# First full kernel for the pre-norm GNN layer: layernorm and node projection, a pipelined edge loop with gather, filter network, in-tile duplicate merging and scatter-add, then the output network

A Trainium2 kernel in raw Bass, reviewed for correctness before it was run.

## The reference

~~~python
import numpy as np
import jax
import jax.numpy as jnp
def _softmax(x, axis=-1):
    return jax.nn.softmax(x, axis=axis)
def _gelu(x):
    return jax.nn.gelu(x, approximate=True)
def _silu(x):
    return jax.nn.silu(x)
def _sigmoid(x):
    return jax.nn.sigmoid(x)
def _layernorm(x, axis=-1, eps=1e-05):
    m = jnp.mean(x, axis=axis, keepdims=True)
    v = jnp.var(x, axis=axis, keepdims=True)
    return (x - m) / jnp.sqrt(v + eps)
def _scatter_add(tgt, idx, src, axis=0):
    return tgt.at[idx].add(src)
def _segment_sum(src, seg, n):
    return jax.ops.segment_sum(src, seg, n)
kernel_name = 'mk_gnn_preln_d1_gnn_r8_4bba0d'
def setup_inputs(seed: int=0):
    np.random.seed(seed)
    _w = jnp.asarray
    def _rec_inputs():
        import jax
        import jax.numpy as jnp
        _gk = jax.random.key(seed)
        x = -0.000202 + 1 * jax.random.normal(jax.random.fold_in(_gk, 1), (12500, 128), jnp.float32)
        src = jax.random.randint(jax.random.fold_in(_gk, 2), (400000,), 0, 12500, jnp.int32)
        dst = jnp.minimum((12500 * jax.random.uniform(jax.random.fold_in(_gk, 3), (400000,)) ** 2.0).astype(jnp.int32), 99999)
        _o = jnp.argsort(dst, stable=True)
        src = src[_o]
        dst = dst[_o]
        edge_attr_20 = jax.random.uniform(jax.random.fold_in(_gk, 12), (400000, 20), jnp.float32, 0.0, 1)
        edge_weight = jax.random.uniform(jax.random.fold_in(_gk, 13), (400000,), jnp.float32, 0.0, 0.999998)
        return (x, src, dst, edge_attr_20, edge_weight)
    x, src, dst, edge_attr_20, edge_weight = _rec_inputs()
    def _L0_gnn_setup():
        import jax, jax.numpy as jnp
        import numpy as np
        from jax.scipy.special import erf
        N_NODES = 6250
        N_EDGES = 100000
        N_BASIS = 128
        N_RBF = 20
        N_FILT = 128
        def smu(x, alpha=0.01, mu=2.5):
            return ((1 + alpha) * x + (1 - alpha) * x * erf(mu * (1 - alpha) * x)) / 2
        key = jax.random.key(seed)
        ks = jax.random.split(key, 16)
        x = jax.random.normal(ks[0], (N_NODES, N_BASIS), dtype=jnp.float32)
        f_ij = jax.random.uniform(ks[1], (N_EDGES, N_RBF), dtype=jnp.float32)
        rcut_ij = jax.random.uniform(ks[2], (N_EDGES,), dtype=jnp.float32)
        idx_i = jnp.sort(jax.random.randint(ks[3], (N_EDGES,), 0, N_NODES))
        idx_j = jax.random.randint(ks[4], (N_EDGES,), 0, N_NODES)
        s = lambda n: 1.0 / np.sqrt(n)
        W_in2f = jax.random.normal(ks[5], (N_FILT, N_BASIS), dtype=jnp.float32) * s(N_BASIS)
        W_f1 = jax.random.normal(ks[6], (N_FILT, N_RBF), dtype=jnp.float32) * s(N_RBF)
        b_f1 = jnp.zeros((N_FILT,), jnp.float32)
        W_f2 = jax.random.normal(ks[7], (N_FILT, N_FILT), dtype=jnp.float32) * s(N_FILT)
        b_f2 = jnp.zeros((N_FILT,), jnp.float32)
        W_o1 = jax.random.normal(ks[8], (N_BASIS, N_FILT), dtype=jnp.float32) * s(N_FILT)
        b_o1 = jnp.zeros((N_BASIS,), jnp.float32)
        W_o2 = jax.random.normal(ks[9], (N_BASIS, N_BASIS), dtype=jnp.float32) * s(N_BASIS)
        b_o2 = jnp.zeros((N_BASIS,), jnp.float32)
        return dict(x=x, f_ij=f_ij, rcut_ij=rcut_ij, idx_i=idx_i, idx_j=idx_j, W_in2f=W_in2f, W_f1=W_f1, b_f1=b_f1, W_f2=W_f2, b_f2=b_f2, W_o1=W_o1, b_o1=b_o1, W_o2=W_o2, b_o2=b_o2)
    _L0_gnn_all = _L0_gnn_setup()
    _L0_gnn_in = {k: v for k, v in _L0_gnn_all.items() if k in ('W_in2f', 'W_f1', 'b_f1', 'W_f2', 'b_f2', 'W_o1', 'b_o1', 'W_o2', 'b_o2')}
    del _L0_gnn_all
    return {'x': x, 'src': src, 'dst': dst, 'edge_attr_20': edge_attr_20, 'edge_weight': edge_weight, 'L0_gnn_W_in2f': _L0_gnn_in['W_in2f'], 'L0_gnn_W_f1': _L0_gnn_in['W_f1'], 'L0_gnn_b_f1': _L0_gnn_in['b_f1'], 'L0_gnn_W_f2': _L0_gnn_in['W_f2'], 'L0_gnn_b_f2': _L0_gnn_in['b_f2'], 'L0_gnn_W_o1': _L0_gnn_in['W_o1'], 'L0_gnn_b_o1': _L0_gnn_in['b_o1'], 'L0_gnn_W_o2': _L0_gnn_in['W_o2'], 'L0_gnn_b_o2': _L0_gnn_in['b_o2']}
def reference(x, src, dst, edge_attr_20, edge_weight, L0_gnn_W_in2f, L0_gnn_W_f1, L0_gnn_b_f1, L0_gnn_W_f2, L0_gnn_b_f2, L0_gnn_W_o1, L0_gnn_b_o1, L0_gnn_W_o2, L0_gnn_b_o2):
    import jax
    import jax.numpy as jnp
    def _L0_gnn_ref(x, f_ij, rcut_ij, idx_i, idx_j, W_in2f, W_f1, b_f1, W_f2, b_f2, W_o1, b_o1, W_o2, b_o2):
        import jax, jax.numpy as jnp
        import numpy as np
        from jax.scipy.special import erf
        N_NODES = 6250
        N_EDGES = 100000
        N_BASIS = 128
        N_RBF = 20
        N_FILT = 128
        def smu(x, alpha=0.01, mu=2.5):
            return ((1 + alpha) * x + (1 - alpha) * x * erf(mu * (1 - alpha) * x)) / 2
        h = x @ W_in2f.T
        Wij = smu(f_ij @ W_f1.T + b_f1) @ W_f2.T + b_f2
        Wij = Wij * rcut_ij[:, None]
        x_ij = h[idx_j] * Wij
        agg = jax.ops.segment_sum(x_ij, idx_i, num_segments=h.shape[0])
        out = smu(agg @ W_o1.T + b_o1) @ W_o2.T + b_o2
        return out
    h = jnp.maximum(_layernorm(x, axis=-1), 0.0)
    x = x + _L0_gnn_ref(h, edge_attr_20, edge_weight, src, dst, L0_gnn_W_in2f, L0_gnn_W_f1, L0_gnn_b_f1, L0_gnn_W_f2, L0_gnn_b_f2, L0_gnn_W_o1, L0_gnn_b_o1, L0_gnn_W_o2, L0_gnn_b_o2)
    return x
_drawn_inputs = setup_inputs
def setup_inputs(seed=0):
    import zlib
    import numpy as np
    out = dict(_drawn_inputs(seed))
    spreads = {'L0_gnn_b_f1': (0.0, 0.1),
     'L0_gnn_b_f2': (0.0, 0.1),
     'L0_gnn_b_o1': (0.0, 0.1),
     'L0_gnn_b_o2': (0.0, 0.1)}
    factors = {}
    for name, (base, spread) in spreads.items():
        noise = np.random.default_rng([zlib.crc32(name.encode()), seed]).standard_normal(out[name].shape)
        drawn = base * np.exp(spread * noise) if base else spread * noise
        out[name] = jnp.asarray(drawn.astype(out[name].dtype))
    for name, factor in factors.items():
        out[name] = (out[name] * factor).astype(out[name].dtype)
    return out
~~~

## The kernel

A first version; none has passed the check yet.

The kernel normalises and projects the nodes into a DRAM table. It then streams 512-edge units through a software pipeline spread over all five engines: filter MLP, gathered rows times filter, merging of edges that share a source within a 128-edge tile, and accumulate-scatter. Merging multiplies by an equality matrix. A second product with power-of-two weights finds the first lane of each source, and the other lanes are redirected to spare rows so that indices within one DMA are unique. Eight sum tables let eight scatters be in flight, and a last pass adds the tables and runs the output MLP with the residual. All ordering uses hand-counted semaphores.

~~~python
import numpy as np
import concourse.bass as bass
from concourse import mybir
from contextlib import ExitStack
F32, BF16, I32 = mybir.dt.float32, mybir.dt.bfloat16, mybir.dt.int32
ALU = mybir.AluOpType
ACT = mybir.ActivationFunctionType
LANES = 128
TILES_U = 4
UNIT = LANES * TILES_U
UNITS_P = 2
PAIR = UNIT * UNITS_P
TILES_P = TILES_U * UNITS_P
BODY = 4
TABLES = TILES_P
NODE_P = 125
NODE_G = 4
SMU_C = 1.01 / 0.99
SMU_W = 0.99 / 2
SMU_S = 2.5 * 0.99
EPS = 1e-5
class Count:
    def __init__(self, base, per_iter=0, i=None):
        self.base, self.per_iter, self.i = base, per_iter, i
    def value(self, times=1, plus=0):
        fixed = self.base * times + plus
        return fixed if self.i is None else self.i * (self.per_iter * times) + fixed
def wait_for(eng, sem, at, times=1, plus=0):
    v = at.value(times, plus)
    if at.i is None and v <= 0:
        return
    eng.wait_ge(sem, v)
def build(nc, n_nodes, n_edges, F, R, t):
    n_units = n_edges // UNIT
    n_pairs = n_units // UNITS_P
    n_tiles = n_edges // LANES
    n_iter = n_units // BODY
    node_tiles = n_nodes // NODE_P
    node_groups = node_tiles // NODE_G
    rows = n_nodes + LANES
    h_table = nc.dram_tensor("h_table", [n_nodes, F], F32, kind="Internal")
    tables = [nc.dram_tensor(f"sum_table{k}", [rows, F], F32, kind="Internal") for k in range(TABLES)]
    ctx = ExitStack()
    with ctx:
        def sb(name, shape, dt=F32):
            return ctx.enter_context(nc.sbuf_tensor(name, shape, dt))
        def ps(name, shape, dt=F32):
            return ctx.enter_context(nc.psum_tensor(name, shape, dt))
        def sem(name):
            return ctx.enter_context(nc.semaphore(name))
        ident = sb("ident", [LANES, LANES])
        ones_bf = sb("ones_bf", [LANES, LANES], BF16)
        zero_rows = sb("zero_rows", [LANES, 2 * F])
        tie_weight = sb("tie_weight", [LANES, 1])
        tie_limit = sb("tie_limit", [LANES, 1])
        lane = sb("lane", [LANES, 1])
        eps = sb("eps", [LANES, 1])
        w_in = sb("w_in", [F, F])
        w_f1 = sb("w_f1", [LANES, F])
        w_f2 = sb("w_f2", [F, F])
        w_o1 = sb("w_o1", [F, F])
        w_o2 = sb("w_o2", [F, F])
        b_o1 = sb("b_o1", [F, 1])
        b_o1s = sb("b_o1s", [F, 1])
        b_o2 = sb("b_o2", [LANES, F])
        b_f2 = sb("b_f2", [1, 3, F])
        b_f2_part = sb("b_f2_part", [1, 3, F], BF16)
        b_f2_rows = sb("b_f2_rows", [LANES, TILES_U, F], BF16)
        x_all = sb("x_all", [NODE_P, node_tiles, F])
        mean_var = sb("mean_var", [NODE_P, node_tiles, 2])
        stats = sb("stats", [NODE_P, node_tiles, 6])
        rstd = sb("rstd", [NODE_P, node_tiles])
        shift = sb("shift", [NODE_P, node_tiles])
        hn = sb("hn", [NODE_P, 2, NODE_G, F])
        hT = sb("hT", [F, 2, NODE_G, NODE_P])
        h_out = sb("h_out", [NODE_P, 2, NODE_G, F])
        src_i = sb("src_i", [LANES, n_tiles], I32)
        dst_i = sb("dst_i", [LANES, n_tiles + TILES_P], I32)
        META = 3
        meta = sb("meta", [LANES, META, n_tiles])
        meta_p = sb("meta_p", [LANES, 2, META, TILES_P])
        dst_p = sb("dst_p", [LANES, 2, TILES_P], I32)
        attr = sb("attr", [LANES, 2, PAIR])
        src_bc = sb("src_bc", [LANES, 2, PAIR], I32)
        hg = sb("hg", [LANES, 2, TILES_P, F])
        y_sb = sb("y_sb", [LANES, 2, TILES_P, F])
        row_idx = sb("row_idx", [LANES, 2, TILES_P], I32)
        erf = sb("erf", [F, 2, UNIT])
        act1 = sb("act1", [F, 2, UNIT])
        same = sb("same", [LANES, 2, TILES_U, LANES])
        msg = sb("msg", [LANES, 2, TILES_U, F])
        redirect = sb("redirect", [LANES, TILES_U])
        p_z = [ps(f"p_z{v}", [LANES, UNIT]) for v in range(2)]
        p_w = [ps(f"p_w{v}", [LANES, TILES_U, F]) for v in range(2)]
        p_y = [ps(f"p_y{v}", [LANES, TILES_U, F]) for v in range(2)]
        p_tie = ps("p_tie", [LANES, 2, TILES_U])
        s_ld = sem("s_ld")
        s_meta = sem("s_meta")
        s_zero = sem("s_zero")
        s_pool = sem("s_pool")
        s_dve = sem("s_dve")
        s_bf2 = sem("s_bf2")
        s_act = sem("s_act")
        s_hn, s_hT, s_hTs, s_hm, s_ho = (sem(n) for n in ("s_hn", "s_hT", "s_hTs", "s_hm", "s_ho"))
        s_hst = [sem(f"s_hst{b}") for b in range(2)]
        s_a_done = sem("s_a_done")
        s_attr = [sem(f"s_attr{q}") for q in range(2)]
        s_srcbc = [sem(f"s_srcbc{q}") for q in range(2)]
        s_hg = [sem(f"s_hg{q}") for q in range(2)]
        s_scat = [sem(f"s_scat{k}") for k in range(TABLES)]
        s_z, s_erf, s_smu, s_w, s_msg, s_same, s_y, s_ysb, s_idx, s_rot = (
            sem(n) for n in ("s_z", "s_erf", "s_smu", "s_w", "s_msg", "s_same", "s_y", "s_ysb", "s_idx", "s_rot"))
        s_dst = sem("s_dst")
        s_metap = sem("s_metap")
        s_red = sem("s_red")
        s_tab = [sem(f"s_tab{b}") for b in range(2)]
        s_ot = [sem(f"s_ot{b}") for b in range(2)]
        s_sum, s_aT, s_aTs, s_u, s_oe, s_os, s_om, s_of, s_ub, s_acc = (
            sem(n) for n in ("s_sum", "s_aT", "s_aTs", "s_u", "s_oe", "s_os", "s_om", "s_of", "s_ub", "s_acc"))
        N_LD = 10
        x_view = t["x"].rearrange("(p n) f -> p n f", p=NODE_P)
        h_view = h_table[:, :].rearrange("(p n) f -> p n f", p=NODE_P)
        out_view = t["out"].rearrange("(p n) f -> p n f", p=NODE_P)
        tab_view = [tb[0:n_nodes, :].rearrange("(p n) f -> p n f", p=NODE_P) for tb in tables]
        tab_in = [hg, y_sb]
        block = ctx.enter_context(nc.Block())
        @block.sync
        def _(sp):
            sp.dma_start(x_all[:, :, :], x_view).then_inc(s_ld, 16)
            for dst, src in ((w_in[:, :], t["w_inT"]), (w_f2[:, :], t["w_f2T"]),
                             (w_o1[:, :], t["w_o1T"]), (w_o2[:, :], t["w_o2T"]),
                             (b_o1[:, :], t["b_o1"]), (b_f2[0:1, 0, :], t["b_f2"]),
                             (b_o2[:, :], t["b_o2"].partition_broadcast(LANES))):
                sp.dma_start(dst, src).then_inc(s_ld, 16)
            sp.wait_ge(s_pool, 1)
            sp.dma_start(w_f1[0:R, :], t["w_f1T"]).then_inc(s_ld, 16)
            sp.dma_start(w_f1[R:R + 1, :], t["b_f1"]).then_inc(s_ld, 16)
            sp.dma_start(src_i[:, :], t["src_col"]).then_inc(s_meta, 16)
            sp.dma_start(dst_i[:, 0:n_tiles], t["dst_col"]).then_inc(s_meta, 16)
            sp.dma_start(meta[:, 2, :], t["weight_col"]).then_inc(s_meta, 16)
            sp.wait_ge(s_dve, 3)
            for part in range(3):
                for k in range(TILES_U):
                    sp.dma_start(b_f2_rows[part:part + 1, k, :], b_f2_part[0:1, part, :]).then_inc(s_bf2, 16)
            with sp.Fori(0, node_groups) as g:
                sp.wait_ge(s_ho, g + 1)
                sp.dma_start(h_view[:, bass.ds(g * NODE_G, NODE_G), :],
                             h_out[:, 0, :, :]).then_inc(s_hst[0], 16)
                sp.wait_ge(s_hst[0], (g + 1) * 16)
                sp.sem_inc(s_a_done, 1)
            def load_pair(p, q):
                wait_for(sp, s_z, p, 2, -2)
                sp.dma_start(attr[0:R, q, :], t["attrT"][:, bass.ds(p.value() * PAIR, PAIR)]).then_inc(s_attr[q], 16)
                wait_for(sp, s_same, p, 2, -2)
                sp.dma_start(src_bc[:, q, :],
                             t["src"][:, bass.ds(p.value() * PAIR, PAIR)].partition_broadcast(LANES)).then_inc(s_srcbc[q], 16)
            sp.wait_ge(s_pool, 2)
            for q in range(2):
                load_pair(Count(q), q)
            with sp.Fori(1, n_iter) as i:
                for q in range(2):
                    load_pair(Count(q, 2, i), q)
            with sp.Fori(0, node_groups) as g:
                sp.wait_ge(s_of, g + 1)
                sp.dma_start(out_view[:, bass.ds(g * NODE_G, NODE_G), :], h_out[:, 0, :, :]).then_inc(s_ot[0], 16)
                sp.wait_ge(s_ot[0], (g + 1) * 16)
                sp.sem_inc(s_acc, 1)
        @block.gpsimd
        def _(pool):
            pool.memset(w_f1[:, :], 0.0).then_inc(s_pool, 1)
            pool.memset(attr[:, :, :], 1.0).then_inc(s_pool, 1)
            pool.memset(zero_rows[:, :], 0.0)
            pool.memset(ones_bf[:, :], 1.0)
            pool.memset(eps[:, :], EPS)
            pool.memset(b_f2_rows[:, :, :], 0.0)
            pool.iota(lane[:, :], pattern=[[0, 1]], base=0, channel_multiplier=1,
                      allow_small_or_imprecise_dtypes=True)
            pool.memset(dst_i[:, n_tiles:], 0)
            pool.memset(ident[:, :], 0.0).then_inc(s_pool, 1)
            pool.wait_ge(s_pool, 3)
            pool.affine_select(out=ident[:, :], in_=ident[:, :], compare_op=ALU.not_equal, fill=1.0, base=0,
                               pattern=[[-1, LANES]], channel_multiplier=1).then_inc(s_pool, 1)
            pool.wait_ge(s_pool, 4)
            for k, tb in enumerate(tables):
                whole = rows // (2 * LANES)
                flat = tb[0:whole * 2 * LANES, :].rearrange("(n p two) f -> p n (two f)", p=LANES, two=2)
                pool.dma_start(flat, zero_rows[:, :].unsqueeze(1).to_broadcast([LANES, whole, 2 * F])).then_inc(s_zero, 16)
                left = rows - whole * 2 * LANES
                if left:
                    pool.dma_start(tb[whole * 2 * LANES:rows, :], zero_rows[0:left, 0:F]).then_inc(s_zero, 16)
            pool.wait_ge(s_zero, 16 * TABLES * (2 if rows % (2 * LANES) else 1))
            pool.wait_ge(s_a_done, node_groups)
            def gather(p, q):
                wait_for(pool, s_dst, p, 1, 1)
                for k in range(TILES_P):
                    pool.wait_ge(s_pool, 4)
                    pool.indirect_dma_start(out=hg[:, q, k, :], out_offset=None, in_=h_table[:, :],
                                            in_offset=bass.IndirectOffsetOnAxis(ap=dst_p[:, q, k:k + 1], axis=0),
                                            ).then_inc(s_hg[q], 16)
            def scatter(p, q):
                for v in range(UNITS_P):
                    wait_for(pool, s_idx, p, 2, v + 1)
                    wait_for(pool, s_ysb, p, 2, v + 1)
                    for k in range(v * TILES_U, (v + 1) * TILES_U):
                        wait_for(pool, s_scat[k], p, 16)
                        pool.wait_ge(s_pool, 4)
                        pool.indirect_dma_start(out=tables[k][:, :],
                                                out_offset=bass.IndirectOffsetOnAxis(ap=row_idx[:, q, k:k + 1], axis=0),
                                                in_=y_sb[:, q, k, :], in_offset=None,
                                                compute_op=ALU.add).then_inc(s_scat[k], 16)
                    pool.sem_inc(s_rot, 1)
            gather(Count(0), 0)
            gather(Count(1), 1)
            scatter(Count(0), 0)
            with pool.Fori(1, n_iter) as i:
                gather(Count(0, 2, i), 0)
                scatter(Count(-1, 2, i), 1)
                gather(Count(1, 2, i), 1)
                scatter(Count(0, 2, i), 0)
            scatter(Count(n_pairs - 1), 1)
            for k in range(TABLES):
                pool.wait_ge(s_scat[k], 16 * n_pairs)
            with pool.Fori(0, node_groups) as g:
                pool.wait_ge(s_sum, g)
                for k in range(TABLES):
                    pool.dma_start(tab_in[k // 4][0:NODE_P, (k // 2) % 2, (k % 2) * 4:(k % 2) * 4 + 4, :],
                                   tab_view[k][:, bass.ds(g * NODE_G, NODE_G), :]).then_inc(s_tab[0], 16)
        @block.scalar
        def _(act):
            act.wait_ge(s_dve, 4)
            act.wait_ge(s_pool, 4)
            act.activation(rstd[:, :], mean_var[:, :, 1], ACT.Sqrt, bias=eps[0:NODE_P, :]).then_inc(s_act, 1)
            act.wait_ge(s_dve, 6)
            with act.Fori(0, node_groups) as g:
                act.wait_ge(s_hT, g)
                for k in range(NODE_G):
                    last = act.activation(hn[:, 0, k, :], x_all[:, bass.ds(g * NODE_G + k, 1), :].rearrange("p a f -> p (a f)"),
                                          ACT.Relu, bias=shift[:, bass.ds(g * NODE_G + k, 1)],
                                          scale=rstd[:, bass.ds(g * NODE_G + k, 1)])
                last.then_inc(s_hn, 1)
                act.wait_ge(s_hm, g + 1)
                act.wait_ge(s_a_done, g)
                act.copy(h_out[:, 0, :, :], p_w[0][0:NODE_P, :, :]).then_inc(s_ho, 1)
            def erf_of(n, v):
                wait_for(act, s_z, n, 1, 1)
                wait_for(act, s_smu, n, 1, -1)
                act.activation(erf[:, v, :], p_z[v][:, :], ACT.Erf, scale=SMU_S).then_inc(s_erf, 1)
            def rows_out(n, q, v):
                wait_for(act, s_y, n, 1, 1)
                wait_for(act, s_rot, n, 1, -1)
                act.copy(y_sb[:, q, v * TILES_U:(v + 1) * TILES_U, :], p_y[v][:, :, :]).then_inc(s_ysb, 1)
            def step(n, c, do_erf=True):
                if do_erf:
                    erf_of(n, c % 2)
                if n.i is not None or n.base >= 2:
                    rows_out(Count(n.base - 2, n.per_iter, n.i), ((c - 2) // 2) % 2, c % 2)
            for c in range(BODY):
                step(Count(c), c)
            with act.Fori(1, n_iter) as i:
                for c in range(BODY):
                    step(Count(c, BODY, i), c)
            for c in range(2):
                step(Count(n_units + c), c, do_erf=False)
            with act.Fori(0, node_groups) as g:
                act.wait_ge(s_u, g + 1)
                act.activation(erf[:, 0, 0:NODE_G * NODE_P], p_z[1][:, 0:NODE_G * NODE_P], ACT.Erf,
                               scale=SMU_S, bias=b_o1s[:, :]).then_inc(s_oe, 1)
        @block.vector
        def _(dve):
            dve.wait_ge(s_ld, 16 * N_LD)
            dve.wait_ge(s_pool, 4)
            dve.tensor_copy(b_f2_part[0:1, 0, :], b_f2[0:1, 0, :]).then_inc(s_dve, 1)
            dve.wait_ge(s_dve, 1)
            dve.tensor_tensor(b_f2[0:1, 1, :], b_f2[0:1, 0, :], b_f2_part[0:1, 0, :], ALU.subtract).then_inc(s_red, 1)
            dve.wait_ge(s_red, 1)
            dve.tensor_copy(b_f2_part[0:1, 1, :], b_f2[0:1, 1, :]).then_inc(s_dve, 1)
            dve.wait_ge(s_dve, 2)
            dve.tensor_tensor(b_f2[0:1, 2, :], b_f2[0:1, 1, :], b_f2_part[0:1, 1, :], ALU.subtract).then_inc(s_red, 1)
            dve.wait_ge(s_red, 2)
            dve.tensor_copy(b_f2_part[0:1, 2, :], b_f2[0:1, 2, :]).then_inc(s_dve, 1)
            for n in range(node_tiles):
                last = dve.bn_stats(stats[:, n, :], x_all[:, n, :])
            last.then_inc(s_red, 1)
            dve.wait_ge(s_red, 3)
            for n in range(node_tiles):
                last = dve.bn_aggr(mean_var[:, n, :], stats[:, n, :])
            last.then_inc(s_dve, 1)
            dve.wait_ge(s_act, 1)
            dve.reciprocal(rstd[:, :], rstd[:, :]).then_inc(s_dve, 1)
            dve.wait_ge(s_dve, 5)
            dve.scalar_tensor_tensor(shift[:, :], mean_var[:, :, 0], -1.0, rstd[:, :], ALU.mult, ALU.mult).then_inc(s_dve, 1)
            dve.tensor_scalar(w_f2[:, :], w_f2[:, :], SMU_W, None, ALU.mult)
            dve.tensor_scalar(w_o2[:, :], w_o2[:, :], SMU_W, None, ALU.mult)
            dve.tensor_scalar(b_o1s[:, :], b_o1[:, :], SMU_S, None, ALU.mult)
            dve.tensor_scalar(tie_limit[:, :].bitcast(I32), lane[:, :], -1.0, 190.0, ALU.mult, ALU.add).then_inc(s_red, 1)
            dve.wait_ge(s_red, 4)
            dve.tensor_scalar(tie_weight[:, :].bitcast(I32), tie_limit[:, :].bitcast(I32), 23, None,
                              ALU.logical_shift_left).then_inc(s_red, 1)
            dve.wait_ge(s_red, 5)
            dve.tensor_scalar(tie_limit[:, :], tie_weight[:, :], 2.5, None, ALU.mult)
            dve.tensor_scalar(lane[:, :], lane[:, :], float(n_nodes), None, ALU.add).then_inc(s_red, 1)
            dve.wait_ge(s_red, 6)
            dve.wait_ge(s_meta, 48)
            dve.tensor_copy(meta[:, 0, :], src_i[:, :])
            dve.tensor_scalar(meta[:, 1, :], src_i[:, :], -1.0, lane[:, :], ALU.mult, ALU.add).then_inc(s_dve, 1)
            dve.wait_ge(s_dve, 7)
            with dve.Fori(0, node_groups) as g:
                dve.wait_ge(s_hT, g + 1)
                dve.wait_ge(s_hm, g)
                dve.tensor_copy(hT[:, 0, :, :], p_y[0][:, :, 0:NODE_P]).then_inc(s_hTs, 1)
            dve.wait_ge(s_ho, node_groups)
            dve.tensor_tensor(x_all[:, :, :], x_all[:, :, :],
                              b_o2[0:NODE_P, :].unsqueeze(1).to_broadcast([NODE_P, node_tiles, F]), ALU.add)
            def pair_meta(p, q):
                dve.tensor_copy(meta_p[:, q, :, :], meta[:, :, bass.ds(p.value() * TILES_P, TILES_P)]).then_inc(s_metap, 1)
                wait_for(dve, s_metap, p, 1, 1)
            def pair_dst(p, q):
                dve.tensor_copy(dst_p[:, q, :], dst_i[:, bass.ds(p.value() * TILES_P, TILES_P)]).then_inc(s_dst, 1)
            def same_source(n, p, q, v):
                cols = slice(v * TILES_U, (v + 1) * TILES_U)
                if v == 0:
                    wait_for(dve, s_srcbc[q], Count(p.base // 2, p.per_iter // 2, p.i), 16, 16)
                wait_for(dve, s_y, n, 1, -1)
                dve.tensor_tensor(same[:, v, :, :],
                                  src_bc[:, q, v * UNIT:(v + 1) * UNIT].rearrange("p (k e) -> p k e", k=TILES_U),
                                  meta_p[:, q, 0, cols].unsqueeze(2).to_broadcast([LANES, TILES_U, LANES]),
                                  ALU.is_equal).then_inc(s_same, 1)
            def smu(n, v):
                wait_for(dve, s_erf, n, 1, 1)
                wait_for(dve, s_w, n, 1, -1)
                dve.scalar_tensor_tensor(act1[:, v, :], erf[:, v, :], SMU_C, p_z[v][:, :], ALU.add, ALU.mult).then_inc(s_smu, 1)
            def message(n, p, q, v):
                wait_for(dve, s_w, n, 1, 1)
                if v == 0:
                    wait_for(dve, s_hg[q], Count(p.base // 2, p.per_iter // 2, p.i), 16 * TILES_P, 16 * TILES_P)
                wait_for(dve, s_y, n, 1, -1)
                for k in range(TILES_U):
                    kk = v * TILES_U + k
                    last = dve.scalar_tensor_tensor(msg[:, v, k, :], p_w[v][:, k, :], meta_p[:, q, 2, kk:kk + 1],
                                                    hg[:, q, kk, :], ALU.mult, ALU.mult)
                last.then_inc(s_msg, 1)
            def row_numbers(n, q, v):
                cols = slice(v * TILES_U, (v + 1) * TILES_U)
                wait_for(dve, s_y, n, 1, 1)
                wait_for(dve, s_rot, n, 1, -1)
                dve.scalar_tensor_tensor(redirect[:, :], p_tie[:, v, :], tie_limit[:, :], meta_p[:, q, 1, cols],
                                         ALU.is_gt, ALU.mult).then_inc(s_red, 1)
                wait_for(dve, s_red, n, 1, 7)
                dve.tensor_tensor(row_idx[:, q, cols], redirect[:, :], meta_p[:, q, 0, cols], ALU.add).then_inc(s_idx, 1)
            def step(i, c, base, new=True):
                def unit(back):
                    return Count(base + c - back, BODY if i is not None else 0, i)
                def pair(back):
                    return Count((base + c - back) // 2, 2 if i is not None else 0, i)
                q0, q1, q2 = ((c - b) // 2 % 2 for b in range(3))
                v0, v1, v2 = ((c - b) % 2 for b in range(3))
                if new and c % 2 == 0:
                    pair_meta(pair(0), q0)
                if new:
                    same_source(unit(0), pair(0), q0, v0)
                    smu(unit(0), v0)
                if i is not None or 1 <= base + c <= n_units:
                    message(unit(1), pair(1), q1, v1)
                if new and c % 2 == 0 and not (i is None and base + c + 2 >= n_units):
                    pair_dst(pair(-2), (q0 + 1) % 2)
                if i is not None or base + c >= 2:
                    row_numbers(unit(2), q2, v2)
            dve.tensor_copy(dst_p[:, 0, :], dst_i[:, 0:TILES_P]).then_inc(s_dst, 1)
            for c in range(BODY):
                step(None, c, 0)
            with dve.Fori(1, n_iter) as i:
                for c in range(BODY):
                    step(i, c, 0)
            for c in range(2):
                step(None, c, n_units, new=False)
            acc = msg[0:NODE_P, 0, :, :]
            act1n = act1[:, 0, 0:NODE_G * NODE_P]
            zb = act1[:, 1, 0:NODE_G * NODE_P]
            with dve.Fori(0, node_groups) as g:
                dve.wait_ge(s_tab[0], (g + 1) * (16 * TABLES))
                dve.wait_ge(s_aT, g)
                for k in range(1, TABLES):
                    prev = tab_in[0][0:NODE_P, 0, 0:4, :] if k == 1 else acc
                    ins = dve.tensor_tensor(acc, prev, tab_in[k // 4][0:NODE_P, (k // 2) % 2, (k % 2) * 4:(k % 2) * 4 + 4, :], ALU.add)
                    ins.then_inc(s_ub, 1)
                    dve.wait_ge(s_ub, g * (TABLES - 1) + k)
                dve.sem_inc(s_sum, 1)
                dve.wait_ge(s_aT, g + 1)
                dve.wait_ge(s_u, g)
                dve.tensor_copy(hT[:, 0, :, :], p_y[0][:, :, 0:NODE_P]).then_inc(s_aTs, 1)
                dve.wait_ge(s_oe, g + 1)
                dve.tensor_scalar(zb, p_z[1][:, 0:NODE_G * NODE_P], b_o1[:, :], None, ALU.add).then_inc(s_oe, 0) if False else \
                    dve.tensor_scalar(zb, p_z[1][:, 0:NODE_G * NODE_P], b_o1[:, :], None, ALU.add).then_inc(s_red, 1)
                dve.wait_ge(s_red, g + (6 + n_units + 1))
                dve.wait_ge(s_om, g)
                dve.scalar_tensor_tensor(act1n, erf[:, 0, 0:NODE_G * NODE_P], SMU_C, zb, ALU.add, ALU.mult).then_inc(s_os, 1)
                dve.wait_ge(s_om, g + 1)
                dve.wait_ge(s_acc, g)
                dve.tensor_tensor(h_out[:, 0, :, :], p_w[0][0:NODE_P, :, :], x_all[:, bass.ds(g * NODE_G, NODE_G), :],
                                  ALU.add).then_inc(s_of, 1)
        @block.tensor
        def _(pe):
            pe.wait_ge(s_ld, 16 * N_LD)
            pe.wait_ge(s_pool, 4)
            with pe.Fori(0, node_groups) as g:
                pe.wait_ge(s_hn, g + 1)
                pe.wait_ge(s_hTs, g)
                for k in range(NODE_G):
                    last = pe.transpose(p_y[0][:, k, 0:NODE_P], hn[:, 0, k, :], ident[0:NODE_P, 0:NODE_P])
                last.then_inc(s_hT, 1)
                pe.wait_ge(s_hTs, g + 1)
                pe.wait_ge(s_ho, g)
                for k in range(NODE_G):
                    last = pe.matmul(p_w[0][0:NODE_P, k, :], hT[:, 0, k, :], w_in[:, :], start=True, stop=True)
                last.then_inc(s_hm, 1)
            pe.wait_ge(s_hTs, node_groups)
            pe.wait_ge(s_ho, node_groups)
            pe.wait_ge(s_dve, 7)
            pe.wait_ge(s_bf2, 16 * 3 * TILES_U)
            def filter1(n, p, q, v):
                if v == 0:
                    wait_for(pe, s_attr[q], Count(p.base // 2, p.per_iter // 2, p.i), 16, 16)
                wait_for(pe, s_smu, n, 1, -1)
                pe.matmul(p_z[v][:, :], w_f1[:, :], attr[:, q, v * UNIT:(v + 1) * UNIT], start=True, stop=True).then_inc(s_z, 1)
            def filter2(n, v):
                wait_for(pe, s_smu, n, 1, 1)
                wait_for(pe, s_msg, n, 1, -1)
                pe.matmul(p_w[v][:, :, :], ones_bf[:, :], b_f2_rows[:, :, :], start=True, stop=False)
                for k in range(TILES_U):
                    last = pe.matmul(p_w[v][:, k, :], act1[:, v, k * LANES:(k + 1) * LANES], w_f2[:, :],
                                     start=False, stop=(k == TILES_U - 1))
                last.then_inc(s_w, 1)
            def sum_same(n, v):
                wait_for(pe, s_msg, n, 1, 1)
                wait_for(pe, s_same, n, 1, 1)
                wait_for(pe, s_idx, n, 1, -1)
                wait_for(pe, s_ysb, n, 1, -1)
                for k in range(TILES_U):
                    pe.matmul(p_tie[:, v, k:k + 1], same[:, v, k, :], tie_weight[:, :], start=True, stop=True)
                    last = pe.matmul(p_y[v][:, k, :], same[:, v, k, :], msg[:, v, k, :], start=True, stop=True)
                last.then_inc(s_y, 1)
            def step(i, c, base, new=True):
                def unit(back):
                    return Count(base + c - back, BODY if i is not None else 0, i)
                if new:
                    filter1(unit(0), Count((base + c) // 2, 2 if i is not None else 0, i), c // 2 % 2, c % 2)
                if i is not None or 1 <= base + c <= n_units:
                    filter2(unit(1), (c - 1) % 2)
                if i is not None or base + c >= 2:
                    sum_same(unit(2), c % 2)
            for c in range(BODY):
                step(None, c, 0)
            with pe.Fori(1, n_iter) as i:
                for c in range(BODY):
                    step(i, c, 0)
            for c in range(2):
                step(None, c, n_units, new=False)
            pe.wait_ge(s_ysb, n_units)
            with pe.Fori(0, node_groups) as g:
                pe.wait_ge(s_sum, g + 1)
                pe.wait_ge(s_aTs, g)
                for k in range(NODE_G):
                    last = pe.transpose(p_y[0][:, k, 0:NODE_P], msg[0:NODE_P, 0, k, :], ident[0:NODE_P, 0:NODE_P])
                last.then_inc(s_aT, 1)
                pe.wait_ge(s_aTs, g + 1)
                pe.wait_ge(s_os, g)
                pe.matmul(p_z[1][:, 0:NODE_G * NODE_P], w_o1[:, :], hT[:, 0, :, :], start=True, stop=True).then_inc(s_u, 1)
                pe.wait_ge(s_os, g + 1)
                pe.wait_ge(s_of, g)
                for k in range(NODE_G):
                    last = pe.matmul(p_w[0][0:NODE_P, k, :], act1[:, 0, k * NODE_P:(k + 1) * NODE_P], w_o2[:, :],
                                     start=True, stop=True)
                last.then_inc(s_om, 1)
def kernel(**inputs):
    import concourse.bacc as bacc
    from concourse.bass_utils import run_bass_kernel_spmd as run
    x = np.asarray(inputs["x"])
    n_nodes, F = x.shape
    attr = np.asarray(inputs["edge_attr_20"])
    n_edges, R = attr.shape
    padded = -(-n_edges // (BODY * UNIT)) * (BODY * UNIT)
    def pad(a):
        out = np.zeros((padded,) + a.shape[1:], a.dtype)
        out[:n_edges] = a
        return out
    def col(a):
        return np.ascontiguousarray(pad(np.asarray(a)).reshape(-1, LANES).T)
    g = {k[len("L0_gnn_"):]: np.asarray(v) for k, v in inputs.items() if k.startswith("L0_gnn_")}
    arrays = {
        "x": np.ascontiguousarray(x),
        "attrT": np.ascontiguousarray(pad(attr).T),
        "src": pad(np.asarray(inputs["src"])).reshape(1, -1),
        "src_col": col(inputs["src"]),
        "dst_col": col(inputs["dst"]),
        "weight_col": col(inputs["edge_weight"]),
        "w_inT": np.ascontiguousarray(g["W_in2f"].T),
        "w_f1T": np.ascontiguousarray(g["W_f1"].T),
        "w_f2T": np.ascontiguousarray(g["W_f2"].T),
        "w_o1T": np.ascontiguousarray(g["W_o1"].T),
        "w_o2T": np.ascontiguousarray(g["W_o2"].T),
        "b_f1": g["b_f1"].reshape(1, F),
        "b_f2": g["b_f2"].reshape(1, F),
        "b_o1": g["b_o1"].reshape(F, 1),
        "b_o2": g["b_o2"].reshape(1, F),
    }
    nc = bacc.Bacc("TRN2", target_bir_lowering=False, num_devices=1)
    t = {k: nc.dram_tensor(f"in_{k}", a.shape, mybir.dt.from_np(a.dtype), kind="ExternalInput").ap()
         for k, a in arrays.items()}
    t["out"] = nc.dram_tensor("out", (n_nodes, F), F32, kind="ExternalOutput").ap()
    build(nc, n_nodes, padded, F, R, t)
    r = run(nc, [{f"in_{k}": a for k, a in arrays.items()}], core_ids=[0])
    return r.results[0]["out"]
~~~

## The check

The check is the build for the chip, then a run in the instruction-level simulator with its race detector on. The run must end, and the outputs must be finite and agree with the reference within bounds. The ways it can end:

A. it passes
B. a data race: two accesses to the same memory (SBUF, PSUM or DRAM) that nothing orders, a PSUM bank conflict among them
C. a semaphore race: a wait that different increments can meet, or an increment or clear that is not ordered with a wait and can change what the wait sees
D. deadlock or hang: instructions wait on each other for ever, whether the build finds the cycle, the simulator stops, or the run times out
E. NaN or inf turns up in an output or on the way
F. wrong values: finite, but they differ from the reference by more than the check allows
G. a read of memory that was never written or still holds another tile's data, or an access out of bounds
H. the build refuses the kernel: no space, an operand or instruction that the hardware rules do not allow, or a check of the builder such as low-precision accumulation
I. the chip stops the program with an error

## The review, before the run

Sizes: 401408 padded edges give 784 units, 392 pairs, 3136 tiles and 196 iterations. There are 25 node groups. SBUF comes to about 184 KiB per partition, under the roughly 208 KiB usable. PSUM uses seven banks: two each for `p_z`, `p_w` and `p_y`, and one for `p_tie`.

**Least trusted: `p_tie = ps("p_tie", [LANES, 2, TILES_U])`.**
- The tensor is 32 bytes per partition, so both `v` halves lie in one bank. `p_y`, `p_w` and `p_z` have one bank per `v`.
- `sum_same(n)` on PE writes half `n%2`. `row_numbers(n-1)` on DVE reads the other half, over the same 128 partitions.
- PE waits for `s_msg >= n+1`, `s_same >= n+1`, `s_idx >= n-1` and `s_ysb >= n-1`. The `s_idx` wait covers `row_numbers` only up to unit n-2, which protects the same half and not the bank.
- DVE step n+1 runs `message(n)`, sometimes `pair_dst`, then `row_numbers(n-1)`. The increment that releases `sum_same(n)` therefore comes just before the DVE read of `p_tie`.
- `row_numbers(n-1)` waits for `s_y >= n` and `s_rot >= n-2`. Neither orders it against `sum_same(n)`.
- Example with n=3: PE needs `s_idx >= 2` (units 0 and 1). DVE then reads `p_tie[:, 0, :]` for unit 2 while PE writes `p_tie[:, 1, k:k+1]`.
- The Trainium skill's page "PSUM — Partial Sum Buffer" says two engines on one bank and quadrant collide even at disjoint columns, and that hardware does not arbitrate. Both sides start off the same event, so real overlap is likely as well as missing order.

**Other buffers, found ordered**
- `p_z[v]`: `filter1(n)` waits `s_smu >= n-1`, and `smu` follows `s_erf`, so both readers are done.
- `p_w[v]`: waits `s_msg >= n-1`. `p_y[v]`: waits `s_ysb >= n-1`. Their two halves are in separate banks.
- `act1`, `erf`, `same`, `msg`: guarded by `s_w`, `s_smu`, `s_y` and `s_y`, each two units back.
- `hg` and `dst_p`: `pair_dst(m+1)` follows the last message of pair m-1, so a gather cannot overwrite live rows. The extra copy for pair 392 reads the zeroed tail of `dst_i`.
- `y_sb` and `row_idx`: `s_rot` counts issues. However, unit n-2 is issued only after `s_scat[k]` shows pair p-2 finished, which covers unit n-4.
- `attr` and `src_bc`: reload waits `2p-2` on `s_z` and `s_same`.
- `h_table` and zeroed tables: Pool waits `s_a_done` 25 and `s_zero` 256.
- Phase A and the last phase process one group at a time, with `h_out`, `hT`, `acc` and the PSUM banks each guarded.

**Counts**
- `s_ld` is 10×16, `s_bf2` is 12×16 and `s_meta` is 48.
- `s_red` is 6 before the loop, so `n+7` matches. The last phase's `g + 6 + 784 + 1` also matches.
- `s_hg[q]` gains 128 per pair of that parity and peaks at 25088. No later gather on that semaphore is in flight at a wait.

**Progress:** DVE step n needs PE step n, which needs DVE step n-1. The `s_dst` wait of `gather(P+1)` needs only DVE step 2P. No cycle was found.

**Values and reads**
- Exponents 190-lane give weights 2^63 down to 2^-64. A first lane sums to less than 2w and a later lane to at least 3w, so the 2.5w limit separates them.
- Redirected rows are `n_nodes + lane`, unique within a DMA and inside `rows`.
- The SMU factors fold correctly into `w_f2` and `w_o2`. The three-part bf16 bias is added unscaled.
- Spare rows of `w_f1` are zero and `attr` is preset to 1. Padding edges have weight 0. No unwritten read was found.

**Build:** `hT[:, 0, :, :]` against a 2-D matmul output, and register offsets on activation scalars, are small unknowns.

Chances: A 7%, B 78%, C 3%, D 3%, E 1%, F 3%, G 1%, H 3%, I 1%.

Forecast: B

## The result

The version failed with a data race.

~~~text
PsumBankConflict: PSUM bank conflict (core 0): PE WRITE(p_tie) and the earlier DVE READ(p_tie) both use PSUM bank 6, partitions 0-31, and nothing orders them: the earlier instruction is DVE instruction #262 and engine PE is only synchronized with DVE instructions through #260. Two engines may not access one 2048-byte PSUM bank within the same 32-partition quadrant at the same time, reads included and whether or not their bytes overlap (here partitions 0-127 on DVE and 0-127 on PE): the bank is one single-ported RAM per partition and the hardware does not arbitrate. On trn2 the NEFF runs to completion and NRT reports TRAINIUM_NC_ERROR_TYPE_PSUM_COLLISION (NRT_EXEC_COMPLETED_WITH_ERR, code 1004), a colliding read can return corrupted data and a colliding Activation or DVE write is mostly dropped; measured for every pairing of a PE write, an Activation read or write and a DVE read or write in one block, clean across quadrants and across banks. Order the two with a semaphore wait, or put them on different banks. (neuron-cc's scheduler fences such pairs, in a pass concourse does not run; Tile serializes the accesses to each PSUM bank.)
Prior Instruction I-989 : DVE TensorScalarPtr wait:S[s_y]>=1 out=[dt.float32@redirect_set:[[4, 128], [1, 4]]] in=[dt.float32@p_tie_set:[[8, 128], [1, 4]], dt.float32@tie_limit_set:[[1, 128], [1, 1]], dt.float32@meta_p_set+8:[[48, 128], [1, 4]]] op0=AluOpType.is_gt reverse0=False op1=AluOpType.mult reverse1=False apply_transpose=False is_tensor_scalar_addr=False is_scalar_tensor_tensor=True is_tensor_tensor_scan=False negate_second_output=False  update:S[s_red]++1
Current Instruction I-1296 :  PE Matmult wait:S[s_same]>=2 out=[dt.float32@p_tie_set+4:[[8, 128], [1, 1]]] in=[dt.float32@tie_weight_set:[[1, 128], [1, 1]], dt.float32@same_set+512:[[1024, 128], [1, 128]]] start_tensor_calc=True stop_tensor_calc=True tile_size=(128, 128) tile_position=(0, 0) 
~~~

## The repair

A later version passed the same check. Against the failing version:

~~~diff
--- before.py
+++ after.py
@@ -15,9 +15,9 @@
 TABLES = TILES_P
 NODE_P = 125
 NODE_G = 4
-SMU_C = 1.01 / 0.99
-SMU_W = 0.99 / 2
-SMU_S = 2.5 * 0.99
+SMU_S = 2.5 * 0.99 * 2 ** 0.5
+SMU_W = 0.99 / SMU_S
+SMU_L = 0.01 / SMU_W
 EPS = 1e-5
 class Count:
     def __init__(self, base, per_iter=0, i=None):
@@ -85,15 +85,15 @@
         hg = sb("hg", [LANES, 2, TILES_P, F])
         y_sb = sb("y_sb", [LANES, 2, TILES_P, F])
         row_idx = sb("row_idx", [LANES, 2, TILES_P], I32)
-        erf = sb("erf", [F, 2, UNIT])
+        gelu = sb("gelu", [F, 2, UNIT])
         act1 = sb("act1", [F, 2, UNIT])
         same = sb("same", [LANES, 2, TILES_U, LANES])
         msg = sb("msg", [LANES, 2, TILES_U, F])
-        redirect = sb("redirect", [LANES, TILES_U])
+        redirect = sb("redirect", [LANES, 2, TILES_U])
         p_z = [ps(f"p_z{v}", [LANES, UNIT]) for v in range(2)]
         p_w = [ps(f"p_w{v}", [LANES, TILES_U, F]) for v in range(2)]
         p_y = [ps(f"p_y{v}", [LANES, TILES_U, F]) for v in range(2)]
-        p_tie = ps("p_tie", [LANES, 2, TILES_U])
+        p_tie = [ps(f"p_tie{v}", [LANES, UNIT]) for v in range(2)]
         s_ld = sem("s_ld")
         s_meta = sem("s_meta")
         s_zero = sem("s_zero")
@@ -108,8 +108,9 @@
         s_srcbc = [sem(f"s_srcbc{q}") for q in range(2)]
         s_hg = [sem(f"s_hg{q}") for q in range(2)]
         s_scat = [sem(f"s_scat{k}") for k in range(TABLES)]
-        s_z, s_erf, s_smu, s_w, s_msg, s_same, s_y, s_ysb, s_idx, s_rot = (
-            sem(n) for n in ("s_z", "s_erf", "s_smu", "s_w", "s_msg", "s_same", "s_y", "s_ysb", "s_idx", "s_rot"))
+        s_z, s_gelu, s_smu, s_w, s_msg, s_same, s_y, s_ysb, s_idx, s_rot = (
+            sem(n) for n in ("s_z", "s_gelu", "s_smu", "s_w", "s_msg", "s_same", "s_y", "s_ysb", "s_idx", "s_rot"))
+        s_go = sem("s_go")
         s_dst = sem("s_dst")
         s_metap = sem("s_metap")
         s_red = sem("s_red")
@@ -192,8 +193,8 @@
             pool.wait_ge(s_a_done, node_groups)
             def gather(p, q):
                 wait_for(pool, s_dst, p, 1, 1)
+                pool.sem_inc(s_go, 1)
                 for k in range(TILES_P):
-                    pool.wait_ge(s_pool, 4)
                     pool.indirect_dma_start(out=hg[:, q, k, :], out_offset=None, in_=h_table[:, :],
                                             in_offset=bass.IndirectOffsetOnAxis(ap=dst_p[:, q, k:k + 1], axis=0),
                                             ).then_inc(s_hg[q], 16)
@@ -203,12 +204,12 @@
                     wait_for(pool, s_ysb, p, 2, v + 1)
                     for k in range(v * TILES_U, (v + 1) * TILES_U):
                         wait_for(pool, s_scat[k], p, 16)
-                        pool.wait_ge(s_pool, 4)
+                    pool.sem_inc(s_rot, 1)
+                    for k in range(v * TILES_U, (v + 1) * TILES_U):
                         pool.indirect_dma_start(out=tables[k][:, :],
                                                 out_offset=bass.IndirectOffsetOnAxis(ap=row_idx[:, q, k:k + 1], axis=0),
                                                 in_=y_sb[:, q, k, :], in_offset=None,
                                                 compute_op=ALU.add).then_inc(s_scat[k], 16)
-                    pool.sem_inc(s_rot, 1)
             gather(Count(0), 0)
             gather(Count(1), 1)
             scatter(Count(0), 0)
@@ -241,17 +242,17 @@
                 act.wait_ge(s_hm, g + 1)
                 act.wait_ge(s_a_done, g)
                 act.copy(h_out[:, 0, :, :], p_w[0][0:NODE_P, :, :]).then_inc(s_ho, 1)
-            def erf_of(n, v):
+            def gelu_of(n, v):
                 wait_for(act, s_z, n, 1, 1)
                 wait_for(act, s_smu, n, 1, -1)
-                act.activation(erf[:, v, :], p_z[v][:, :], ACT.Erf, scale=SMU_S).then_inc(s_erf, 1)
+                act.activation(gelu[:, v, :], p_z[v][:, :], ACT.Gelu, scale=SMU_S).then_inc(s_gelu, 1)
             def rows_out(n, q, v):
                 wait_for(act, s_y, n, 1, 1)
                 wait_for(act, s_rot, n, 1, -1)
                 act.copy(y_sb[:, q, v * TILES_U:(v + 1) * TILES_U, :], p_y[v][:, :, :]).then_inc(s_ysb, 1)
-            def step(n, c, do_erf=True):
-                if do_erf:
-                    erf_of(n, c % 2)
+            def step(n, c, do_gelu=True):
+                if do_gelu:
+                    gelu_of(n, c % 2)
                 if n.i is not None or n.base >= 2:
                     rows_out(Count(n.base - 2, n.per_iter, n.i), ((c - 2) // 2) % 2, c % 2)
             for c in range(BODY):
@@ -260,10 +261,10 @@
                 for c in range(BODY):
                     step(Count(c, BODY, i), c)
             for c in range(2):
-                step(Count(n_units + c), c, do_erf=False)
+                step(Count(n_units + c), c, do_gelu=False)
             with act.Fori(0, node_groups) as g:
                 act.wait_ge(s_u, g + 1)
-                act.activation(erf[:, 0, 0:NODE_G * NODE_P], p_z[1][:, 0:NODE_G * NODE_P], ACT.Erf,
+                act.activation(gelu[:, 0, 0:NODE_G * NODE_P], p_z[1][:, 0:NODE_G * NODE_P], ACT.Gelu,
                                scale=SMU_S, bias=b_o1s[:, :]).then_inc(s_oe, 1)
         @block.vector
         def _(dve):
@@ -312,6 +313,7 @@
             dve.tensor_tensor(x_all[:, :, :], x_all[:, :, :],
                               b_o2[0:NODE_P, :].unsqueeze(1).to_broadcast([NODE_P, node_tiles, F]), ALU.add)
             def pair_meta(p, q):
+                wait_for(dve, s_idx, p, 2, -2)
                 dve.tensor_copy(meta_p[:, q, :, :], meta[:, :, bass.ds(p.value() * TILES_P, TILES_P)]).then_inc(s_metap, 1)
                 wait_for(dve, s_metap, p, 1, 1)
             def pair_dst(p, q):
@@ -326,9 +328,9 @@
                                   meta_p[:, q, 0, cols].unsqueeze(2).to_broadcast([LANES, TILES_U, LANES]),
                                   ALU.is_equal).then_inc(s_same, 1)
             def smu(n, v):
-                wait_for(dve, s_erf, n, 1, 1)
+                wait_for(dve, s_gelu, n, 1, 1)
                 wait_for(dve, s_w, n, 1, -1)
-                dve.scalar_tensor_tensor(act1[:, v, :], erf[:, v, :], SMU_C, p_z[v][:, :], ALU.add, ALU.mult).then_inc(s_smu, 1)
+                dve.scalar_tensor_tensor(act1[:, v, :], p_z[v][:, :], SMU_L, gelu[:, v, :], ALU.mult, ALU.add).then_inc(s_smu, 1)
             def message(n, p, q, v):
                 wait_for(dve, s_w, n, 1, 1)
                 if v == 0:
@@ -343,10 +345,10 @@
                 cols = slice(v * TILES_U, (v + 1) * TILES_U)
                 wait_for(dve, s_y, n, 1, 1)
                 wait_for(dve, s_rot, n, 1, -1)
-                dve.scalar_tensor_tensor(redirect[:, :], p_tie[:, v, :], tie_limit[:, :], meta_p[:, q, 1, cols],
+                dve.scalar_tensor_tensor(redirect[:, v, :], p_tie[v][:, 0:TILES_U], tie_limit[:, :], meta_p[:, q, 1, cols],
                                          ALU.is_gt, ALU.mult).then_inc(s_red, 1)
                 wait_for(dve, s_red, n, 1, 7)
-                dve.tensor_tensor(row_idx[:, q, cols], redirect[:, :], meta_p[:, q, 0, cols], ALU.add).then_inc(s_idx, 1)
+                dve.tensor_tensor(row_idx[:, q, cols], redirect[:, v, :], meta_p[:, q, 0, cols], ALU.add).then_inc(s_idx, 1)
             def step(i, c, base, new=True):
                 def unit(back):
                     return Count(base + c - back, BODY if i is not None else 0, i)
@@ -389,11 +391,10 @@
                 dve.wait_ge(s_u, g)
                 dve.tensor_copy(hT[:, 0, :, :], p_y[0][:, :, 0:NODE_P]).then_inc(s_aTs, 1)
                 dve.wait_ge(s_oe, g + 1)
-                dve.tensor_scalar(zb, p_z[1][:, 0:NODE_G * NODE_P], b_o1[:, :], None, ALU.add).then_inc(s_oe, 0) if False else \
-                    dve.tensor_scalar(zb, p_z[1][:, 0:NODE_G * NODE_P], b_o1[:, :], None, ALU.add).then_inc(s_red, 1)
+                dve.tensor_scalar(zb, p_z[1][:, 0:NODE_G * NODE_P], b_o1[:, :], None, ALU.add).then_inc(s_red, 1)
                 dve.wait_ge(s_red, g + (6 + n_units + 1))
                 dve.wait_ge(s_om, g)
-                dve.scalar_tensor_tensor(act1n, erf[:, 0, 0:NODE_G * NODE_P], SMU_C, zb, ALU.add, ALU.mult).then_inc(s_os, 1)
+                dve.scalar_tensor_tensor(act1n, zb, SMU_L, gelu[:, 0, 0:NODE_G * NODE_P], ALU.mult, ALU.add).then_inc(s_os, 1)
                 dve.wait_ge(s_om, g + 1)
                 dve.wait_ge(s_acc, g)
                 dve.tensor_tensor(h_out[:, 0, :, :], p_w[0][0:NODE_P, :, :], x_all[:, bass.ds(g * NODE_G, NODE_G), :],
@@ -436,7 +437,7 @@
                 wait_for(pe, s_idx, n, 1, -1)
                 wait_for(pe, s_ysb, n, 1, -1)
                 for k in range(TILES_U):
-                    pe.matmul(p_tie[:, v, k:k + 1], same[:, v, k, :], tie_weight[:, :], start=True, stop=True)
+                    pe.matmul(p_tie[v][:, k:k + 1], same[:, v, k, :], tie_weight[:, :], start=True, stop=True)
                     last = pe.matmul(p_y[v][:, k, :], same[:, v, k, :], msg[:, v, k, :], start=True, stop=True)
                 last.then_inc(s_y, 1)
             def step(i, c, base, new=True):
~~~

## Which parts matter

Each of these was run through the same check:

- the repair without its part at lines 195 to 211 (from `for k in range(TILES_P):`) of the failing version: passed the check

## Why

**The fault.** `p_tie = ps("p_tie", [LANES, 2, TILES_U])` holds eight fp32 per partition, 32 bytes. Both `v` halves therefore lie in one 2048-byte bank, bank 6 in the message. The waits treat the halves as separate buffers. In `sum_same` PE has `wait_for(pe, s_idx, n, 1, -1)`, which covers DVE's `row_numbers` only up to unit n-2, the last user of the same half. The reader of the other half, `row_numbers(n-1)`, is left unordered.

**The trip in the message.**
- The DVE instruction waits for `s_y` >= 1 and reads `p_tie_set` at offset 0, so it is `row_numbers` for unit 0.
- The PE instruction waits for `s_same` >= 2 and writes `p_tie_set+4`, so it is the first matmul of `sum_same` for unit 1.
- For n=1 the `s_idx` target is 0, and `wait_for` drops it because of `if at.i is None and v <= 0`. The `s_ysb` wait goes the same way.
- What remains is `s_msg` >= 2 and `s_same` >= 2.
- In DVE step c=2 the tail is `message(1)`, whose last instruction raises `s_msg` to 2, then the `pair_dst` copy, then the `redirect` instruction of `row_numbers(0)`.

That matches the numbers: PE is synchronized through #260, the copy would be #261, and the `p_tie` read is #262. The event that frees PE comes two DVE instructions before the read. In the steady loop `s_idx` >= n-1 is no better, since it still stops one unit short.

**What removes it.** Three edits belong together:
- `p_tie = [ps(f"p_tie{v}", [LANES, UNIT]) for v in range(2)]` gives each half 512 fp32, a whole bank.
- The reader becomes `p_tie[v][:, 0:TILES_U]`.
- The writer becomes `p_tie[v][:, k:k + 1]`.

Six banks were already taken by `p_z`, `p_w` and `p_y`, so all eight are now in use. Units n and n-1 touch different banks. Reuse of one bank is ordered both ways: `s_y` >= n+1 before the read, and `s_idx` >= n-1 before the next write. This cures the race, because the two engines no longer meet in one bank.

**What is unrelated.**
- Replacing Erf by Gelu, with new `SMU_S`, `SMU_W` and `SMU_L`, is the same function by algebra.
- `s_go` is incremented and never waited on.
- Deleting the `s_oe` expression under `if False` changes no instruction.
- The two-slot `redirect` and the new `s_idx` wait in `pair_meta` concern SBUF buffers used on DVE, not bank 6.
- The Pool edits in the gather and scatter loops, among them the earlier `pool.sem_inc(s_rot, 1)`, were not needed for the pass. The repair without the part at lines 195 to 211 passed.

**What is not settled.** The `p_tie` edits alone were not run. The check reported one complaint for the failing version, so the runs do not show whether the `redirect`, `pair_meta` or Gelu edits were needed for a later one. Keeping one bank and waiting for `s_idx` >= n in `sum_same` would also order the pair, with less overlap; not run.

## On a chip

Yes, where the two accesses overlap in time: the Trainium skill's page "PSUM — Partial Sum Buffer" reports that a TensorE write and a VectorE read of one bank and quadrant raise `PSUM_COLLISION`, even at disjoint columns. The run ends with status 1004 and the colliding read can return wrong data (a smaller share for small reads such as this one), which here could corrupt the test that chooses scatter rows. The code puts the two accesses close together after one semaphore event, but no chip run of this kernel is shown.

## The review in hindsight

The review named the cause and the letter. The deciding step was to size the tensor, "32 bytes per partition, so both `v` halves lie in one bank", and then to ask what `wait_for(pe, s_idx, n, 1, -1)` covers: "only up to unit n-2, which protects the same half and not the bank". It also gave the DVE order, `message(n)`, sometimes `pair_dst`, then `row_numbers(n-1)`, which is the sequence behind #260 to #262.

Its worked example used n=3. The earliest case is n=1, where the `s_idx` wait has a target of 0 and disappears; that is the one the tool met.

The list of ordered buffers omits `redirect`, which had a single slot, and `meta_p`. The repair changed the handling of both. No run shows that either mattered, but a complete review would have closed them.

Its argument that `s_rot` protects `y_sb` and `row_idx` with the increment after the DMA issue is supported: the repair with the old lines there passed.

## What to carry to other kernels

When a PSUM tensor is double-buffered, work out its bytes per partition and see which bank each half falls in. Small halves of one tensor can share a bank, and then a wait that protects one half from its own last user is not enough. Give each half its own bank and keep the waits that guard its reuse, or order every pair of accesses that different engines make to the shared one. Check the first trips separately, because waits with targets of zero or less order nothing, dropped by a helper or not, and leave them with fewer edges than the steady loop.
